# A change to a kernel

A Trainium2 kernel in raw Bass. Each change is traced through the code before it is run; then its result is given, and at the end why.

## The inputs

From the reference program:

~~~python
kernel_name = 'mk_xattn_ffn_d1_seqx_r4_8eb517'
~~~

The reference program's inputs, by name, type and shape:

~~~text
x: float32 [16, 256, 256]
ctx_1024: float32 [16, 256, 256]
L0_xattn_Wq1: float32 [256, 512]
L0_xattn_Wk1: float32 [256, 512]
L0_xattn_Wv1: float32 [256, 512]
L0_xattn_Wk2: float32 [256, 512]
L0_xattn_Wv2: float32 [256, 512]
L0_xattn_Wo: float32 [512, 256]
L0_xattn_bo: float32 [256]
L0_ffn_shared_w1: float32 [512, 256]
L0_ffn_shared_w2: float32 [256, 512]
L0_ffn_expert_w1: float32 [8, 512, 256]
L0_ffn_expert_w2: float32 [8, 256, 512]
L0_ffn_router_w: float32 [8, 256]
L0_ffn_ln_gamma: float32 [256]
L0_ffn_ln_beta: float32 [256]
~~~

## The kernel

This version passes the check below. Parts that the changes do not touch are left out, as marked.

~~~python
from contextlib import ExitStack
import concourse.bass as bass
from concourse import mybir
F32 = mybir.dt.float32
F16 = mybir.dt.float16
F32R = mybir.dt.float32r
I32 = mybir.dt.int32
U32 = mybir.dt.uint32
ALU = mybir.AluOpType
ACT = mybir.ActivationFunctionType
AX = mybir.AxisListType
P = 128
B, T, D = 16, 256, 256
HEADS, DH = 8, 64
INNER = HEADS * DH
KEYS = 2 * T
DC = D // P
IC = INNER // P
# ... lines 19 to 25 stand in the diff
QSCALE = DH ** -0.5
HSCALE = 16.0
RSCALE = 64.0
TILES = B * TB
# ... lines 30 to 38 stand in the diff
TAIL_AT = {0: OT0, 1: WO0, 3: OT1, 4: WO1, 7: HT, 9: ROUTER, 10: UP0, 11: UP1, 14: DOWN}
TAIL = 9
SHARED_Q = 2
PREP = 3
def xattn_ffn(nc, x, ctx_in, wq1, wk1, wv1, wk2, wv2, wo, bo, sw1, sw2, ew1, ew2, router_w, gamma, beta, out):
    rows = nc.dram_tensor("rows", [B * T, 2 * D], F32, kind="Internal").ap()
    with ExitStack() as ctx:
        def sb(name, shape, dt):
            return ctx.enter_context(nc.sbuf_tensor(name, shape, dt))
        def bank(name):
            return ctx.enter_context(nc.psum_tensor(name, [P, 512], F32))
# ... lines 50 to 52 left out
        ident16 = sb("ident16", [P, P], F16)
        ones = sb("ones", [P, P], F32)
# ... lines 55 to 57 left out
        WQ, WK1, WV1, WK2, WV2 = range(5)
        w_hi = sb("w_hi", [P, 5, DC, INNER], F32R)
        w_lo = sb("w_lo", [P, 5, DC, INNER], F32R)
# ... lines 61 to 69 left out
        bo_row = sb("bo_row", [P, D], F32)
        small = sb("small", [P, D], F32)
        rw_hi = sb("rw_hi", [P, DC, E], F16)
        rw_lo = sb("rw_lo", [P, DC, E], F16)
        x_in = sb("x_in", [P, TB, D], F32)
        c_in = sb("c_in", [P, TB, D], F32)
        x1 = sb("x1", [P, TB, D], F32)
# ... lines 77 to 80 left out
        xt_hi = sb("xt_hi", [P, DC, KEYS], F32R)
        xt_lo = sb("xt_lo", [P, DC, KEYS], F32R)
        q_stage = [sb(f"q_stage{i}", [P, 2, 2, T], F16) for i in range(2)]
# ... lines 84 to 90 stand in the diff
        w_half = sb("w_half", [P, 2, FC], F32)
        above = sb("above", [P, 1024], F16)
        under = sb("under", [P, 1024], F16)
        probs = [sb(f"probs{i}", [P, KEYS], F32) for i in range(2)]
# ... lines 95 to 100 stand in the diff
        ot_lo = sb("ot_lo", [P, IC, P], F32R)
        xb = sb("xb", [P, TB, D], F32)
        x2 = sb("x2", [P, TB, D], F32)
# ... lines 104 to 107 left out
        row = sb("row", [P, TB, 2 * D], F32)
        ht = sb("ht", [P, DC, T], F32)
        ht_hi = sb("ht_hi", [P, DC, T], F16)
        ht_lo = sb("ht_lo", [P, DC, T], F16)
        logits = sb("logits", [P, TILES, E], F32)
        th = sb("th", [P, 2, T], F32)
        gate = [sb(f"gate{i}", [P, 2, T], F32) for i in range(2)]
        g_hi = sb("g_hi", [P, FC, T], F16)
# ... lines 116 to 123 stand in the diff
        small_in = sem("small_in")
        rw_in = sem("rw_in")
        gb_in = sem("gb_in")
# ... lines 127 to 133 left out
        c_loaded = sem("c_loaded")
# ... lines 135 to 139 left out
        f_full = sem("f_full")
        f_hi = sem("f_hi")
        f_lo = sem("f_lo")
# ... lines 143 to 147 left out
        half_ready = sem("half_ready")
        half_up_ready = sem("half_up_ready")
        sign_ready = sem("sign_ready")
        tern_ready = sem("tern_ready")
        tern_moved = sem("tern_moved")
# ... lines 153 to 159 left out
        inv_ready = sem("inv_ready")
        normed = sem("normed")
# ... lines 162 to 212 left out
        def at_least(eng, s, value):
            if isinstance(value, int) and value <= 0:
                return
            eng.wait_ge(s, value)
        def slots(eng, body):
            for b in range(-1, 2):
                body(b, b % 2, (b + 1) // 2)
            with eng.Fori(1, B // 2 - 1) as i:
                body(i * 2, 0, i)
                body(i * 2 + 1, 1, i + 1)
            for b in range(B - 2, B + 1):
                body(b, b % 2, (b + 1) // 2)
        def is_static(b):
            return isinstance(b, int)
        def has_front(b):
            return not is_static(b) or b + 1 < B
        def has_attention(b):
            return not is_static(b) or 0 <= b < B
        def has_tail(b):
# ... lines 232 to 237 stand in the diff
                mm = nc.tensor.matmul(o, l, r, start=(n == 0), stop=(n == len(terms) - 1))
            return mm
        x_v = x.rearrange("b (t p) d -> b p t d", p=P)
        c_v = ctx_in.rearrange("b (t p) d -> b p t d", p=P)
        rows_v = rows.rearrange("(b t p) d -> b p t d", p=P, t=TB)
        ew1_v = ew1.rearrange("e (c p) d -> e p c d", p=P)
# ... lines 244 to 252 stand in the diff
        landing = [a.rearrange("p a b -> p (a b)").bitcast(F32) for a in landing]
        diag = probs[0][:, 0:2 * P].rearrange("p (c t) -> p c t", c=DC)
        score_e = probs[0][:, 0:TILES * E].rearrange("p (t e) -> p t e", e=E)
        hot = probs[0][:, TILES * E:2 * TILES * E].rearrange("p (t e) -> p t e", e=E)
        exps = probs[1][:, 0:TILES * E].rearrange("p (t e) -> p t e", e=E)
        incl = probs[1][:, TILES * E:2 * TILES * E].rearrange("p (t e) -> p t e", e=E)
# ... lines 259 to 269 left out
        slot_prob = th[:, 0, 96:96 + SLOTS]
# ... lines 271 to 288 left out
        map_probs = v_st[0][:, :, :, :, :].rearrange("p a b h t -> p (a b h t)")[:, 0:TILES * 2 * SLOTS]\
            .rearrange("p (t g a) -> p t g a", g=2, a=SLOTS)
        diag_all = k_st[1][:, :, :].rearrange("p a b -> p (a b)").bitcast(F32)
        row_scales = k_st[0][:, :, :].rearrange("p a b -> p (a b)").bitcast(F32)\
            .rearrange("p (e d) -> p e d", e=E)
        g_rows = [row[:, 0, :], row[:, 1, :], probs[0][:, :], probs[1][:, :]]
# ... lines 295 to 297 left out
        e_up = [x1[:, 0:2, :].rearrange("p a b -> p (a b)"), x2[:, 0:2, :].rearrange("p a b -> p (a b)")]
        e_tanh = [xb[:, :, :].rearrange("p a b -> p (a b)"), c_in[:, :, :].rearrange("p a b -> p (a b)")]
        e_gate = [o_sb[:, 0, :], o_sb[:, 1, :]]
# ... lines 301 to 306 stand in the diff
            sp.dma_start(x_in[:, :, :], x_v[0]).then_inc(x_loaded, 16)
            sp.dma_start(c_in[:, :, :], c_v[0]).then_inc(c_loaded, 16)
            for n, w in ((WV2, wv2), (WQ, wq1), (WK1, wk1), (WK2, wk2), (WV1, wv1)):
                sp.dma_start(landing[n].rearrange("p (c n) -> p c n", c=DC),
# ... lines 311 to 313 left out
            sp.dma_start(raw_up, sw1.rearrange("(c p) d -> p c d", p=P)).then_inc(raw_loaded, 16)
# ... lines 315 to 318 left out
            sp.wait_ge(tern_ready, 1)
            sp.dma_start(raw_down, sw2.rearrange("(c p) f -> p c f", p=P)).then_inc(raw_loaded, 16)
            sp.wait_ge(prep_full, 1)
            sp.dma_start(small[0:1, :], bo.rearrange("(a n) -> a n", a=1)).then_inc(small_in, 16)
            def body(b, par, e):
                f, t, fp = b + 1, b - 1, 1 - par
                if has_front(b):
                    at_least(sp, tern_ready, f + SHARED_Q)
                    src = (ew1_v if fp == 0 else ew2_v)[bass.ds(e, 1)].rearrange("e p c d -> p (e c) d")
                    sp.dma_start(raw_up if fp == 0 else raw_down, src).then_inc(raw_loaded, 16)
                    if not is_static(b) or f + 1 < B:
                        nb = bass.ds(f + 1, 1)
                        sp.wait_ge(f_full, f * FRONT + SHARED_Q + FC_CTX + 1)
                        sp.dma_start(c_in[:, :, :], c_v[nb].rearrange("b p t d -> p (b t) d")).then_inc(c_loaded, 16)
                        sp.wait_ge(x1_ready, f + 1)
                        sp.dma_start(x_in[:, :, :], x_v[nb].rearrange("b p t d -> p (b t) d")).then_inc(x_loaded, 16)
                    for s in range(2):
                        sp.wait_ge(f_lo, f * SPLIT + Q0 + s + 1)
                        for odd in range(2):
                            for half in range(2):
                                sp.dma_start(q_st[fp][half * DH:(half + 1) * DH, 4 * s + odd:4 * s + odd + 3:2, :, :],
                                             q_stage[s][odd * DH:(odd + 1) * DH, :, :, :]).then_inc(q_stacked[s], 16)
                    for c in range(IC):
                        sp.wait_ge(f_lo, f * SPLIT + K0 + c + 1)
# ... lines 343 to 357 left out
        def _(pool):
            g = nc.gpsimd
            g.memset(ident[:, :], 0.0).then_inc(const_ready, 1)
            g.memset(ident16[:, :], 0.0).then_inc(const_ready, 1)
            g.memset(below16[:, :], 1.0).then_inc(const_ready, 1)
            g.memset(ones[:, :], 1.0).then_inc(const_ready, 1)
            g.memset(ones16[:, :], 1.0).then_inc(const_ready, 1)
            g.memset(minus_half[:, :], -0.5).then_inc(const_ready, 1)
            pool.wait_ge(const_ready, 6)
            for m in (ident, ident16):
                g.affine_select(out=m[:, :], in_=m[:, :], compare_op=ALU.not_equal, fill=1.0, base=0,
# ... lines 369 to 390 stand in the diff
                        pool.wait_ge(gate_ready, t * 2 + j + 1)
                        sc = up_scale[:, E, 2 * j:2 * j + 2].unsqueeze(2).broadcast_to([P, 2, T])
                        g.tensor_tensor(gate[j][:, :, :], gate[j][:, :, :], sc, ALU.mult).then_inc(gated, 1)
                        pool.wait_ge(g_hi_ready, t * 2 + j + 1)
                        g.tensor_tensor(g_lo[:, 2 * j:2 * j + 2, :], gate[j][:, :, :], g_hi[:, 2 * j:2 * j + 2, :],
                                        ALU.subtract).then_inc(g_lo_ready, 1)
                    pool.wait_ge(shared_ready, t + 1)
                    g.tensor_tensor(row[:, :, 0:D], row[:, :, 0:D], x2[:, :, :], ALU.add).then_inc(r_ready, 1)
            slots(pool, body)
            pool.wait_ge(rows_stored, 16 * B)
# ... lines 401 to 416 left out
            def gather(a):
                if a >= RING:
                    pool.wait_ge(e_out, a - RING + 1)
                g.indirect_dma_start(out=g_rows[a % RING], out_offset=None, in_=rows,
                                     in_offset=bass.IndirectOffsetOnAxis(ap=slot_idx[:, a:a + 1], axis=0),
                                     bounds_check=B * T - 1, oob_is_err=False).then_inc(gathered[a % RING], 16)
            for a in range(RING):
                gather(a)
            for a in range(SLOTS):
# ... lines 426 to 428 left out
                g.tensor_tensor(e_res[a % 2], e_yv[a % 2], g_rows[a % RING][:, 0:D], ALU.add).then_inc(e_out, 1)
                pool.wait_ge(e_out, a + 1)
                g.indirect_dma_start(out=out, out_offset=bass.IndirectOffsetOnAxis(ap=slot_idx[:, a:a + 1], axis=0),
                                     in_=e_res[a % 2], in_offset=None,
                                     bounds_check=B * T - 1, oob_is_err=False).then_inc(stored[a % 2], 16)
# ... lines 434 to 438 left out
        def _(act):
            a_ = nc.scalar.activation
            for n in range(5):
                act.wait_ge(weights_in, 16 * 6)
# ... lines 443 to 460 stand in the diff
            a_(shared_row[:, :], TBK[:, 0:D], ACT.Copy).then_inc(prep_free, 1)
            act.wait_ge(gb_in, 32)
# ... lines 463 to 486 stand in the diff
                    act.wait_ge(t_full, t * TAIL + j + 1)
                    a_(ot_hi[:, :, :], TBK[:, :].rearrange("p (c t) -> p c t", c=IC), ACT.Copy)\
                        .then_inc(ot_hi_ready, 1)
                elif j == HT:
                    act.wait_ge(t_full, t * TAIL + j + 1)
                    for c in range(DC):
                        last = a_(ht[:, c, :], tb2[:, c, :], ACT.Identity, bias=gb[:, 1, c:c + 1], scale=gb[:, 0, c:c + 1])
                    last.then_inc(ht_ready, 1)
                    act.wait_ge(ht_ready, t + 1)
                    a_(ht_hi[:, :, :], ht[:, :, :], ACT.Copy).then_inc(h_hi_ready, 1)
                elif j == ROUTER:
                    act.wait_ge(t_full, t * TAIL + j + 1)
                    a_(logits[:, bass.ds(t * TB, TB), :], TBK[:, 0:TB * E].rearrange("p (t e) -> p t e", e=E),
                       ACT.Copy).then_inc(logits_ready, 1)
# ... lines 501 to 506 left out
            def body(b, par, e):
                for u in units_of(b):
                    g = b * UNITS + u
                    if has_front(b) and u - 1 in FRONT_AT:
                        front_hi(b, par, e, FRONT_AT[u - 1])
                    if has_tail(b) and u - 1 in TAIL_AT:
                        tail_act(b, TAIL_AT[u - 1])
                    if (has_attention(b) and not (is_static(b) and b == 0 and u == 0)) or (is_static(b) and b == B and u == 0):
                        act.wait_ge(pt_ready, g)
                        if not (is_static(b) and b == 0 and u < 3):
                            act.wait_ge(pv_done, g - 2)
                        a_(pt_hi[(u + 1) % 2][:, :, :], PT[(u + 1) % 2][:, :].rearrange("p (k i) -> p k i", k=KB),
                           ACT.Copy).then_inc(pt_hi_ready, 1)
                    if has_attention(b):
# ... lines 521 to 534 stand in the diff
                v = S[s][:, 0:DC * P].rearrange("p (c t) -> p c t", c=DC)
                if not (is_static(a) and a < 2):
                    act.wait_ge(e_ht_lo, a - 1)
                for c in range(DC):
                    last = a_(e_htf[s][:, c, :], v[:, c, :], ACT.Identity, bias=gb[:, 1, c:c + 1], scale=gb[:, 0, c:c + 1])
                last.then_inc(e_ht, 1)
                act.wait_ge(e_ht, a + 1)
                if not (is_static(a) and a < 2):
                    act.wait_ge(e_up_full, a - 1)
                a_(e_hth[s], e_htf[s], ACT.Copy).then_inc(e_ht_hi, 1)
            def tanh_and_hi(a, s):
                act.wait_ge(e_u, a + 1)
                a_(e_tanh[s], e_up[s], ACT.Tanh, scale=1.0 / HSCALE).then_inc(e_th, 1)
# ... lines 548 to 550 left out
                a_(e_gh[s], e_gate[s], ACT.Copy).then_inc(e_g_hi, 1)
# ... lines 552 to 565 left out
        def _(dve):
            v = nc.vector
            for n in range(5):
                dve.wait_ge(w_hi_ready, n + 1)
                v.scalar_tensor_tensor(w_lo[:, n, :, :].rearrange("p c n -> p (c n)"), landing[n],
                                       QSCALE if n == WQ else 1.0,
                                       w_hi[:, n, :, :].rearrange("p c n -> p (c n)").bitcast(F32),
                                       ALU.mult, ALU.subtract).then_inc(w_lo_ready, 1)
            dve.wait_ge(w_hi_ready, 6)
            v.tensor_tensor(wo_lo[:, :, :], landing[5].rearrange("p (c n) -> p c n", c=IC),
                            wo_hi[:, :, :].bitcast(F32), ALU.subtract).then_inc(w_lo_ready, 1)
            def quantise(n, e, down, stage):
                cols, width = (DC, FW) if down else (FC, D)
                raw = raw_down if down else raw_up
                if stage == 0:
                    row_scale(n, e, cols, width, raw, down)
                    return
                if stage == 1:
                    dve.wait_ge(half_ready, n * 3 + 3)
                    at_least(dve, f_full, quant_job(n - 1))
                if stage < 3:
                    side = w_half[:, stage - 1, 0:cols].unsqueeze(2).broadcast_to([P, cols, 1024 // cols])
                    dst = (above, under)[stage - 1][:, :].rearrange("p (c d) -> p c d", c=cols)
                    v.tensor_tensor(dst, raw, side, ALU.is_gt if stage == 1 else ALU.is_lt).then_inc(sign_ready, 1)
                    return
                dve.wait_ge(sign_ready, n * 2 + 2)
                v.tensor_tensor(above[:, :], above[:, :], under[:, :], ALU.subtract).then_inc(tern_ready, 1)
            def row_scale(n, e, cols, width, raw, down):
                dve.wait_ge(raw_loaded, (n + 1) * 16)
                v.tensor_reduce(w_abs[:, 0:cols], raw, AX.X, ALU.add, apply_absolute_value=True).then_inc(abs_ready, 1)
                dve.wait_ge(abs_ready, n + 1)
                v.tensor_scalar(w_abs[:, 0:cols], w_abs[:, 0:cols], 1.0 / width, EPS, ALU.mult, ALU.max)\
                    .then_inc(scale_ready, 1)
                dve.wait_ge(scale_ready, n + 1)
                v.tensor_scalar(w_half[:, 0, 0:cols], w_abs[:, 0:cols], 0.5, None, ALU.mult).then_inc(half_ready, 1)
                v.tensor_scalar(w_half[:, 1, 0:cols], w_abs[:, 0:cols], -0.5, None, ALU.mult).then_inc(half_ready, 1)
                dst = (down_scale if down else up_scale)[:, bass.ds(e, 1), 0:cols].rearrange("p a c -> p (a c)")
                v.tensor_scalar(dst, w_abs[:, 0:cols], 1.0 / HSCALE if down else HSCALE / 2, None, ALU.mult)\
# ... lines 604 to 613 stand in the diff
            v.scalar_tensor_tensor(rw_lo[:, :, :].rearrange("p c e -> p (c e)"), TBK[:, 0:DC * E], RSCALE,
                                   rw_hi[:, :, :].rearrange("p c e -> p (c e)"), ALU.mult, ALU.subtract)\
                .then_inc(prep_free, 1)
            for stage in range(4):
                quantise(1, E, True, stage)
            dve.wait_ge(half_ready, 6)
            for c in range(DC):
# ... lines 621 to 637 left out
            def normalise_front(b):
                f = b + 1
                dve.wait_ge(rs1_ready, f + 1)
                for i in range(TB):
                    last = v.tensor_scalar(x1[:, i, :], x_in[:, i, :], mv1[:, i, 0:1], rs1[:, i:i + 1],
                                           ALU.subtract, ALU.mult)
# ... lines 644 to 671 stand in the diff
                    .then_inc(normed, 1)
            def tail_dve(b, j):
                t = b - 1
                if j in (OT0, OT1):
                    dve.wait_ge(ot_hi_ready, t * 2 + (j == OT1) + 1)
                    v.tensor_tensor(ot_lo[:, :, :], TBK[:, :].rearrange("p (c t) -> p c t", c=IC),
                                    ot_hi[:, :, :].bitcast(F32), ALU.subtract).then_inc(ot_lo_ready, 1)
                elif j in (WO0, WO1):
                    i = int(j == WO1)
                    dve.wait_ge(t_full, t * TAIL + j + 1)
                    if i == 0:
                        dve.wait_ge(xb_ready, t + 1)
                        at_least(dve, r_ready, t)
                    v.tensor_tensor(x2[:, i, :], TBK[:, 0:D], xb[:, i, :], ALU.add).then_inc(x2_ready, 1)
# ... lines 686 to 719 left out
            def body(b, par, e):
                for u in units_of(b):
# ... lines 722 to 726 left out
                    if has_front(b) and u - 1 in FRONT_AT:
                        front_lo(b, par, FRONT_AT[u - 1])
                    if has_tail(b) and u - 1 in TAIL_AT:
                        tail_dve(b, TAIL_AT[u - 1])
                    if (has_attention(b) and not (is_static(b) and b == 0 and u == 0)) or (is_static(b) and b == B and u == 0):
                        s = (u + 1) % 2
                        dve.wait_ge(pt_hi_ready, g)
                        v.tensor_tensor(pt_lo[s][:, :, :], PT[s][:, :].rearrange("p (k i) -> p k i", k=KB),
                                        pt_hi[s][:, :, :], ALU.subtract).then_inc(pt_lo_ready, 1)
                    if u % 4 == 1 and ((has_attention(b) and not (is_static(b) and b == 0 and u == 1)) or
                                       (is_static(b) and b == B and u == 1)):
                        normalise_heads(b * 4 + u // 4 - 1, (u // 4 - 1) % 4)
                    if has_front(b):
                        if u == 0:
# ... lines 741 to 750 stand in the diff
                        if u == 7:
                            layernorm_tail(b)
                        if u == 12:
# ... lines 754 to 762 left out
            def spread(ap, shape, axis):
                return ap.unsqueeze(axis).broadcast_to(shape)
            TE = [P, TILES, E]
            dve.wait_ge(logits_ready, B)
# ... lines 767 to 828 left out
            def split_lo(a, s):
                dve.wait_ge(e_ht_hi, a + 1)
                v.tensor_tensor(e_htl[s], e_htf[s], e_hth[s], ALU.subtract).then_inc(e_ht_lo, 1)
            def gate_up(a, s):
                e = dve.value_load(tile_ei[0:1, bass.ds(a, 1)], min_val=0, max_val=E - 1)
                dve.wait_ge(e_up_full, a + 1)
                sc = up_scale[:, bass.ds(e, 1), :].rearrange("p a c -> p (a c)")
                v.tensor_tensor(e_up[s].rearrange("p (c t) -> p c t", c=FC),
                                PT[s][:, :].rearrange("p (c t) -> p c t", c=FC),
                                spread(sc, [P, FC, P], 2), ALU.mult).then_inc(e_u, 1)
                return e
            def gate_out(a, s):
# ... lines 841 to 843 left out
                v.tensor_tensor(e_gl[s], e_gate[s], e_gh[s], ALU.subtract).then_inc(e_g_lo, 1)
            def scale_out(a, s):
                e = dve.value_load(tile_ei[0:1, bass.ds(a, 1)], min_val=0, max_val=E - 1)
# ... lines 847 to 853 stand in the diff
                split_lo(a, 1)
                gate_up(a - 1, 0)
                gate_out(a - 1, 0)
                if not (is_static(a) and a < 2):
# ... lines 858 to 873 left out
            scale_out(SLOTS - 2, 0)
            scale_out(SLOTS - 1, 1)
# ... lines 876 to 896 stand in the diff
            pe.wait_ge(diag_ready, DC)
            pe.wait_ge(prep_free, 2)
            mm(TBK[:, 0:D], ones[:, :], diag[:, :, :], start=True, stop=True).then_inc(prep_full, 1)
            pe.wait_ge(prep_free, PREP)
# ... lines 901 to 938 stand in the diff
                g = b * UNITS + u
                ib, h = u // HEADS, u % HEADS
# ... lines 941 to 944 left out
                if not (is_static(b) and b == 0 and u < 2):
                    pe.wait_ge(probs_ready, g - 1)
                for k in range(2):
                    last = mm(S[u % 2][:, :], q_st[par][:, h, k, ib * P:(ib + 1) * P], k_st[par][:, h, :],
                              start=(k == 0), stop=(k == 1))
                last.then_inc(scores_ready, 1)
            def transpose_probs(g, s, ring):
                pe.wait_ge(probs_ready, g + 1)
                if ring:
                    pe.wait_ge(pt_lo_ready, g - 1)
                for k in range(KB):
                    last = nc.tensor.transpose(PT[s][:, k * P:(k + 1) * P], probs[s][:, k * P:(k + 1) * P], ident[:, :])
                last.then_inc(pt_ready, 1)
            def weigh_values(g, u, par, group, ring):
                h, k = u % HEADS, u // 4
# ... lines 960 to 966 stand in the diff
                    last = mm(o1, pt_lo[u % 2][:, jb, :], v_st[par][:, 0, jb, h, :], start=False, stop=(jb == KB - 1))
                last.then_inc(pv_done, 1)
            def tail_job(b, j):
# ... lines 970 to 974 left out
                at_least(pe, read, count)
                if j in (OT0, OT1):
                    i = int(j == OT1)
                    pe.wait_ge(normed, t * 4 + 2 * i + 2)
# ... lines 979 to 989 left out
                elif j == ROUTER:
                    pe.wait_ge(h_lo_ready, t + 1)
                    for i in range(TB):
                        tok = slice(i * P, (i + 1) * P)
                        last = split_product(TBK[:, i * E:(i + 1) * E],
                                             [(ht_hi[:, c, tok], ht_lo[:, c, tok], rw_hi[:, c, :], rw_lo[:, c, :])
                                              for c in range(DC)])
                elif j in (UP0, UP1):
                    for k in range(2):
                        n = 2 * (j - UP0) + k
                        for c in range(DC):
                            w = up16[:, E, c, n * P:(n + 1) * P]
                            mm(tb2[:, k, :], w, ht_hi[:, c, :], start=(c == 0), stop=False)
                            last = mm(tb2[:, k, :], w, ht_lo[:, c, :], start=False, stop=(c == DC - 1))
                else:
                    pe.wait_ge(g_lo_ready, t * 2 + 2)
                    for i in range(TB):
                        tok = slice(i * P, (i + 1) * P)
                        for c in range(FC):
                            mm(tb2[:, i, :], g_hi[:, c, tok], down16[:, E, c, :], start=(c == 0), stop=False)
                            last = mm(tb2[:, i, :], g_lo[:, c, tok], down16[:, E, c, :], start=False, stop=(c == FC - 1))
                last.then_inc(t_full, 1)
            def body(b, par, e):
                last_slot = is_static(b) and b == B
                for u in units_of(b):
                    g = b * UNITS + u
                    if (has_attention(b) and not (is_static(b) and b == 0 and u == 0)) or (last_slot and u == 0):
                        transpose_probs(g - 1, (u + 1) % 2, not (is_static(b) and g - 1 < 2))
                    if (has_attention(b) and not (is_static(b) and b == 0 and u < 2)) or (last_slot and u < 2):
                        pu = (u - 2) % UNITS
                        pp = par if u >= 2 else 1 - par
                        weigh_values(g - 2, pu, pp, b * 4 + (u - 2) // 4, not (is_static(b) and g - 2 < 8))
                    if u + 1 < UNITS and has_attention(b):
                        scores(b, par, u + 1)
                    elif u + 1 == UNITS and (not is_static(b) or b + 1 < B):
                        scores(b + 1, 1 - par, 0)
                    if has_tail(b) and u in TAIL_AT:
                        tail_job(b, TAIL_AT[u])
                    if has_front(b) and u in FRONT_AT:
                        front_job(b, par, FRONT_AT[u])
            slots(pe, body)
            pe.wait_ge(onehot_ready, 1)
            mm(S[0][:, 0:TILES * E], below16[:, :], hot16, start=True, stop=True)
            mm(S[1][:, 0:TILES * E], ones16[:, :], hot16, start=True, stop=True).then_inc(ranks_ready, 1)
# ... lines 1034 to 1040 stand in the diff
                for i in range(TILES):
                    last = mm(TBK[:, n * 2 * SLOTS:(n + 1) * 2 * SLOTS].rearrange("p (g a) -> p g a", g=2),
                              lane_hot[:, i, :], m[:, i, :, :], start=(i == 0), stop=(i == TILES - 1))
            last.then_inc(slots_ready, 1)
            pe.wait_ge(table_ready, 1)
            def rows_to_columns(a, s, k, n):
                pe.wait_ge(gathered[k], (n + 1) * 16)
                if not (is_static(a) and a < 2):
                    pe.wait_ge(e_ht, a - 1)
                for c in range(DC):
                    last = nc.tensor.transpose(S[s][:, c * P:(c + 1) * P], g_rows[k][:, D + c * P:D + (c + 1) * P],
                                               ident[:, :])
                last.then_inc(e_ht_full, 1)
            def up(a, s):
                e = pe.value_load(tile_ei[0:1, bass.ds(a, 1)], min_val=0, max_val=E - 1)
                pe.wait_ge(e_ht_lo, a + 1)
                if not (is_static(a) and a < 2):
                    pe.wait_ge(e_u, a - 1)
                for n in range(FC):
                    for c in range(DC):
                        w = up16[:, bass.ds(e, 1), c, n * P:(n + 1) * P].rearrange("p a f -> p (a f)")
                        o1 = PT[s][:, n * P:(n + 1) * P]
                        mm(o1, w, e_hth[s][:, c, :], start=(c == 0), stop=False)
                        last = mm(o1, w, e_htl[s][:, c, :], start=False, stop=(c == DC - 1))
                last.then_inc(e_up_full, 1)
            def down(a, s):
                e = pe.value_load(tile_ei[0:1, bass.ds(a, 1)], min_val=0, max_val=E - 1)
                pe.wait_ge(e_g_lo, a + 1)
                if not (is_static(a) and a < 2):
# ... lines 1070 to 1077 stand in the diff
                down(a - 2, 0)
                rows_to_columns(a, 0, k, n)
                up(a, 0)
                down(a - 1, 1)
# ... lines 1082 to 1109 left out
~~~

## The check

Each version is built for the chip and then run in the instruction-level simulator with its race detector on. The run must end, and the outputs must be finite and agree with the reference within bounds. A version can fail by a data race, a semaphore race, a deadlock, NaN or inf, wrong values, a read of memory that it has not written, or a refusal by the build. The simulator fills memory that was never written with NaN and refuses most reads of bytes that still belong to an earlier tile.

## Change 1, to the kernel above

~~~diff
--- before.py
+++ after.py
@@ -19,7 +19,6 @@
 TB = T // P
 KB = KEYS // P
 UNITS = TB * HEADS
-VW = DH + 1
 E, FW = 8, 512
 FC = FW // P
 EPS = 1e-5
@@ -30,9 +29,8 @@
 SLOTS = TILES + E
 RING = 4
 ABSENT = 8192
-FC_CTX, V2, V3, FC_X, Q0, Q1, K0, K1, K2, K3, V0, V1, QUANT = range(13)
-FRONT_AT = {0: FC_CTX, 2: V2, 3: V3, 4: FC_X, 5: Q0, 6: Q1, 7: K0, 8: K1, 9: K2, 10: K3, 11: V0, 12: V1, 14: QUANT}
-QUANTISE_AT = {6: 0, 8: 1, 11: 2, 13: 3}
+FC_CTX, V2, FC_X, V3, Q0, Q1, K0, K1, K2, K3, V0, V1, QUANT = range(13)
+FRONT_AT = {0: FC_CTX, 2: V2, 3: FC_X, 4: V3, 5: Q0, 6: Q1, 7: K0, 8: K1, 9: K2, 10: K3, 11: V0, 12: V1, 14: QUANT}
 FRONT = 13
 SPLIT = 12
 OT0, WO0, OT1, WO1, HT, ROUTER, UP0, UP1, DOWN = range(9)
@@ -84,7 +82,7 @@
         k_stage = [sb(f"k_stage{i}", [P, 2, KEYS], F16) for i in range(2)]
         q_st = [sb(f"q_st{i}", [P, HEADS, 2, T], F16) for i in range(2)]
         k_st = [sb(f"k_st{i}", [P, HEADS, KEYS], F16) for i in range(2)]
-        v_st = [sb(f"v_st{i}", [P, 2, KB, HEADS, VW], F16) for i in range(2)]
+        v_st = [sb(f"v_st{i}", [P, 2, KB, HEADS, DH], F16) for i in range(2)]
         pause = sb("pause", [P, 1], F32)
         w_raw = sb("w_raw", [P, 1024], F32)
         w_abs = sb("w_abs", [P, FC], F32)
@@ -95,6 +93,7 @@
         neg_max = sb("neg_max", [P, 4], F32)
         pt_hi = [sb(f"pt_hi{i}", [P, KB, P], F16) for i in range(2)]
         pt_lo = [sb(f"pt_lo{i}", [P, KB, P], F16) for i in range(2)]
+        sums = sb("sums", [P, UNITS], F32)
         inv_sum = sb("inv_sum", [P, 4], F32)
         o_sb = sb("o_sb", [P, TB, INNER], F32)
         ot_hi = sb("ot_hi", [P, IC, P], F32R)
@@ -116,8 +115,8 @@
         g_lo = sb("g_lo", [P, FC, T], F16)
         S = [bank("S0"), bank("S1")]
         PT = [bank("PT0"), bank("PT1")]
-        O = [bank("O0"), bank("O1")]
-        FB = bank("FB")
+        O = bank("O")
+        FB = [bank("FB0"), bank("FB1")]
         TBK = bank("TBK")
         const_ready = sem("const_ready")
         weights_in = sem("weights_in")
@@ -232,6 +231,10 @@
             return not is_static(b) or b >= 1
         def units_of(b):
             return range(UNITS)
+        def quant_job(n):
+            if is_static(n) and n < SHARED_Q:
+                return n + 1
+            return (n - SHARED_Q) * FRONT + SHARED_Q + QUANT + 1
         def split_product(o, pairs):
             terms = [t for (lh, ll, rh, rl) in pairs for t in ((lh, rh), (lh, rl), (ll, rh))]
             for n, (l, r) in enumerate(terms):
@@ -244,9 +247,9 @@
         ew2_v = ew2.rearrange("e (c p) f -> e p c f", p=P)
         raw_up = w_raw[:, :].rearrange("p (c d) -> p c d", c=FC)
         raw_down = w_raw[:, :].rearrange("p (c f) -> p c f", c=DC)
-        fb2 = FB[:, :].rearrange("p (c t) -> p c t", c=2)
-        fb_heads = FB[:, :].rearrange("p (h d) -> p h d", h=HEADS)
-        fb16 = FB[:, :].bitcast(F16)
+        fb2 = [a[:, :].rearrange("p (c t) -> p c t", c=2) for a in FB]
+        fb_heads = [a[:, :].rearrange("p (h d) -> p h d", h=HEADS) for a in FB]
+        fb16 = [a[:, :].bitcast(F16) for a in FB]
         tb2 = TBK[:, :].rearrange("p (c t) -> p c t", c=2)
         landing = [k_st[0][:, 0:4, :], k_st[0][:, 4:8, :], k_st[1][:, 0:4, :], k_st[1][:, 4:8, :],
                    q_st[1][:, 0:4, :, :].rearrange("p h a t -> p h (a t)"), q_st[1][:, 4:8, :, :].rearrange("p h a t -> p h (a t)")]
@@ -301,6 +304,7 @@
         e_gh = [k_stage[0][:, 0, :], k_stage[0][:, 1, :]]
         e_gl = [k_stage[1][:, 0, :], k_stage[1][:, 1, :]]
         e_yv = [w_raw[:, 0:D], w_raw[:, D:2 * D]]
+        OE = [O[:, 0:D], FB[1][:, 0:D]]
         e_res = [w_raw[:, 2 * D:3 * D], w_raw[:, 3 * D:4 * D]]
         @block.sync
         def _(sp):
@@ -369,22 +373,35 @@
                                 pattern=[[-1, P]], channel_multiplier=1).then_inc(const_ready, 1)
             g.affine_select(out=below16[:, :], in_=below16[:, :], compare_op=ALU.is_gt, fill=0.0, base=0,
                             pattern=[[1, P]], channel_multiplier=-1).then_inc(const_ready, 1)
-            for i in range(2):
-                g.memset(v_st[i][:, 0, :, :, DH:VW], 1.0).then_inc(const_ready, 1)
-                g.memset(v_st[i][:, 1, :, :, DH:VW], 0.0).then_inc(const_ready, 1)
             def body(b, par, e):
-                f, t = b + 1, b - 1
+                f, t, fp = b + 1, b - 1, 1 - par
                 if has_front(b):
                     pool.wait_ge(ve1_ready, f + 1)
                     g.tensor_tensor(rs1[:, :], ve1[:, :], minus_half[:, :], ALU.pow).then_inc(rs1_ready, 1)
+                def compare(stage):
+                    n, down = f + SHARED_Q, fp == 1
+                    cols, raw = (DC, raw_down) if down else (FC, raw_up)
+                    if stage == 0:
+                        pool.wait_ge(half_ready, n * 3 + 3)
+                        pool.wait_ge(f_full, quant_job(n - 1))
+                    side = w_half[:, stage, 0:cols].unsqueeze(2).broadcast_to([P, cols, 1024 // cols])
+                    dst = (above, under)[stage][:, :].rearrange("p (c d) -> p c d", c=cols)
+                    g.tensor_tensor(dst, raw, side, ALU.is_lt if stage else ALU.is_gt).then_inc(sign_ready, 1)
+                if has_front(b) and not has_tail(b):
+                    compare(0)
+                    compare(1)
                 if has_tail(b):
                     pool.wait_ge(xr_loaded, (t + 1) * 16)
                     if is_static(b) and b == 1:
                         pool.wait_ge(prep_free, PREP)
                     g.tensor_tensor(xb[:, :, :], xb[:, :, :], bo_row[:, :].unsqueeze(1).broadcast_to([P, TB, D]),
                                     ALU.add).then_inc(xb_ready, 1)
+                    if has_front(b):
+                        compare(0)
                     pool.wait_ge(ve2_ready, t + 1)
                     g.tensor_tensor(rs2[:, :], ve2[:, :], minus_half[:, :], ALU.pow).then_inc(rs2_ready, 1)
+                    if has_front(b):
+                        compare(1)
                     pool.wait_ge(h_hi_ready, t + 1)
                     g.tensor_tensor(ht_lo[:, :, :], ht[:, :, :], ht_hi[:, :, :], ALU.subtract).then_inc(h_lo_ready, 1)
                     for j in range(2):
@@ -443,18 +460,18 @@
                 a_(w_hi[:, n, :, :], landing[n].rearrange("p (c n) -> p c n", c=DC), ACT.Copy,
                    scale=QSCALE if n == WQ else 1.0).then_inc(w_hi_ready, 1)
             a_(wo_hi[:, :, :], landing[5].rearrange("p (c n) -> p c n", c=IC), ACT.Copy).then_inc(w_hi_ready, 1)
-            def ternary_move(n, e, down):
+            def ternary_move(n, e, down, k):
                 act.wait_ge(f_full, n[0])
                 if down:
                     dst = down16[:, bass.ds(e, 1), :, :].rearrange("p a c d -> p (a c d)")
                 else:
                     dst = up16[:, bass.ds(e, 1), :, :].rearrange("p a c f -> p (a c f)")
-                a_(dst, fb16, ACT.Copy).then_inc(tern_moved, 1)
-            ternary_move((1,), E, False)
+                a_(dst, fb16[k], ACT.Copy).then_inc(tern_moved, 1)
+            ternary_move((1,), E, False, 1)
             act.wait_ge(prep_full, 1)
             tbr = TBK[:, 0:DC * E].rearrange("p (c e) -> p c e", c=DC)
             a_(rw_hi[:, :, :], tbr, ACT.Copy, scale=RSCALE).then_inc(rw_hi_ready, 1)
-            ternary_move((2,), E, True)
+            ternary_move((2,), E, True, 1)
             act.wait_ge(prep_full, 2)
             a_(bo_row[:, :], TBK[:, 0:D], ACT.Copy).then_inc(prep_free, 1)
             act.wait_ge(prep_full, 3)
@@ -463,24 +480,25 @@
             act.wait_ge(half_up_ready, 1)
             def front_hi(b, par, e, j):
                 f, fp = b + 1, 1 - par
+                k = (j + fp) % 2
                 if j == QUANT:
                     ternary_move((f * FRONT + SHARED_Q + QUANT + 1,),
-                                 e, fp == 1)
+                                 e, fp == 1, k)
                     return
                 act.wait_ge(f_full, f * FRONT + SHARED_Q + j + 1)
                 if j in (FC_CTX, FC_X):
                     lo = T if j == FC_CTX else 0
-                    a_(xt_hi[:, :, lo:lo + T], fb2, ACT.Copy).then_inc(f_hi, 1)
+                    a_(xt_hi[:, :, lo:lo + T], fb2[k], ACT.Copy).then_inc(f_hi, 1)
                 elif j in (V0, V1, V2, V3):
                     jb = {V0: 0, V1: 1, V2: 2, V3: 3}[j]
-                    a_(v_st[fp][:, 0, jb, :, 0:DH], fb_heads, ACT.Copy).then_inc(f_hi, 1)
+                    a_(v_st[fp][:, 0, jb, :, 0:DH], fb_heads[k], ACT.Copy).then_inc(f_hi, 1)
                 elif j in (Q0, Q1):
                     at_least(act, q_stacked[j - Q0], f * 64)
-                    a_(q_stage[j - Q0][:, :, 0, :], fb2, ACT.Copy).then_inc(f_hi, 1)
+                    a_(q_stage[j - Q0][:, :, 0, :], fb2[k], ACT.Copy).then_inc(f_hi, 1)
                 else:
                     c = j - K0
                     at_least(act, k_stacked[c % 2], f * 128 + 64 * (c // 2))
-                    a_(k_stage[c % 2][:, 0, :], FB[:, :], ACT.Copy).then_inc(f_hi, 1)
+                    a_(k_stage[c % 2][:, 0, :], FB[k][:, :], ACT.Copy).then_inc(f_hi, 1)
             def tail_act(b, j):
                 t = b - 1
                 if j in (OT0, OT1):
@@ -521,14 +539,15 @@
                         act.wait_ge(max_ready, g + 1)
                         if not (is_static(b) and b == 0 and u < 2):
                             act.wait_ge(pt_ready, g - 1)
-                        a_(probs[u % 2][:, :], S[u % 2][:, :], ACT.Exp, bias=neg_max[:, u % 4:u % 4 + 1])\
+                        a_(probs[u % 2][:, :], S[u % 2][:, :], ACT.Exp, bias=neg_max[:, u % 4:u % 4 + 1],
+                           accum_out=sums[:, u:u + 1])\
                             .then_inc(probs_ready, 1)
             slots(act, body)
             act.wait_ge(dve_step, 2)
             a_(exps, exps, ACT.Exp, scale=1.0 / RSCALE).then_inc(exps_ready, 1)
             for n in range(4):
                 act.wait_ge(rowscale_full, n + 1)
-                a_(row_scales[:, 2 * n:2 * n + 2, :], FB[:, :].rearrange("p (e d) -> p e d", e=2), ACT.Copy)\
+                a_(row_scales[:, 2 * n:2 * n + 2, :], FB[0][:, :].rearrange("p (e d) -> p e d", e=2), ACT.Copy)\
                     .then_inc(rowscale_free, 1)
             def split_ht(a, s):
                 act.wait_ge(e_ht_full, a + 1)
@@ -604,10 +623,6 @@
                     .then_inc(half_ready, 1)
                 if is_static(n) and n == 0:
                     v.tensor_scalar(half_up[:, :], w_abs[:, :], 0.5, None, ALU.mult).then_inc(half_up_ready, 1)
-            def quant_job(n):
-                if is_static(n) and n < SHARED_Q:
-                    return n + 1
-                return (n - SHARED_Q) * FRONT + SHARED_Q + QUANT + 1
             for stage in range(4):
                 quantise(0, E, False, stage)
             dve.wait_ge(rw_hi_ready, 1)
@@ -644,28 +659,29 @@
                 last.then_inc(x1_ready, 1)
             def front_lo(b, par, j):
                 f, fp = b + 1, 1 - par
+                k = (j + fp) % 2
                 if j == QUANT:
                     return
                 n = j
                 dve.wait_ge(f_hi, f * SPLIT + n + 1)
                 if j in (FC_CTX, FC_X):
                     lo = T if j == FC_CTX else 0
-                    v.tensor_tensor(xt_lo[:, :, lo:lo + T], fb2, xt_hi[:, :, lo:lo + T].bitcast(F32), ALU.subtract)\
+                    v.tensor_tensor(xt_lo[:, :, lo:lo + T], fb2[k], xt_hi[:, :, lo:lo + T].bitcast(F32), ALU.subtract)\
                         .then_inc(f_lo, 1)
                 elif j in (V0, V1, V2, V3):
                     jb = {V0: 0, V1: 1, V2: 2, V3: 3}[j]
-                    v.tensor_tensor(v_st[fp][:, 1, jb, :, 0:DH], fb_heads, v_st[fp][:, 0, jb, :, 0:DH], ALU.subtract)\
+                    v.tensor_tensor(v_st[fp][:, 1, jb, :, 0:DH], fb_heads[k], v_st[fp][:, 0, jb, :, 0:DH], ALU.subtract)\
                         .then_inc(f_lo, 1)
                 elif j in (Q0, Q1):
                     s = j - Q0
-                    v.tensor_tensor(q_stage[s][:, :, 1, :], fb2, q_stage[s][:, :, 0, :], ALU.subtract).then_inc(f_lo, 1)
+                    v.tensor_tensor(q_stage[s][:, :, 1, :], fb2[k], q_stage[s][:, :, 0, :], ALU.subtract).then_inc(f_lo, 1)
                 else:
                     s = (j - K0) % 2
-                    v.tensor_tensor(k_stage[s][:, 1, :], FB[:, :], k_stage[s][:, 0, :], ALU.subtract).then_inc(f_lo, 1)
+                    v.tensor_tensor(k_stage[s][:, 1, :], FB[k][:, :], k_stage[s][:, 0, :], ALU.subtract).then_inc(f_lo, 1)
             def normalise_heads(n, k):
-                o4 = O[k % 2][:, 0:4 * VW].rearrange("p (h d) -> p h d", h=4)
+                o4 = O[:, (k % 2) * 4 * DH:(k % 2 + 1) * 4 * DH].rearrange("p (h d) -> p h d", h=4)
                 dve.wait_ge(pv_done, (n + 1) * 4)
-                v.reciprocal(inv_sum[:, :], o4[:, :, DH]).then_inc(inv_ready, 1)
+                v.reciprocal(inv_sum[:, :], sums[:, 4 * k:4 * k + 4]).then_inc(inv_ready, 1)
                 dve.wait_ge(inv_ready, n + 1)
                 dst = o_sb[:, k // 2, (k % 2) * 4 * DH:(k % 2 + 1) * 4 * DH].rearrange("p (h d) -> p h d", h=4)
                 v.tensor_tensor(dst, o4[:, :, 0:DH], inv_sum[:, :].unsqueeze(2).broadcast_to([P, 4, DH]), ALU.mult)\
@@ -741,10 +757,12 @@
                             stats_front(b)
                         if u == 1:
                             variance_front(b)
-                        if u == 3:
+                        if u == 2:
                             normalise_front(b)
-                        if u in QUANTISE_AT:
-                            quantise(b + 1 + SHARED_Q, e, par == 0, QUANTISE_AT[u])
+                        if u == 4:
+                            quantise(b + 1 + SHARED_Q, e, par == 0, 0)
+                        if u == 12:
+                            quantise(b + 1 + SHARED_Q, e, par == 0, 3)
                     if has_tail(b):
                         if u - 1 in TAIL_AT:
                             residual_stats(b, TAIL_AT[u - 1])
@@ -847,7 +865,7 @@
                 dve.wait_ge(e_down_full, a + 1)
                 if not (is_static(a) and a < 2):
                     dve.wait_ge(e_out, a - 1)
-                v.scalar_tensor_tensor(e_yv[s], O[s][:, 0:D], slot_prob[:, bass.ds(a, 1)],
+                v.scalar_tensor_tensor(e_yv[s], OE[s], slot_prob[:, bass.ds(a, 1)],
                                        row_scales[:, bass.ds(e, 1), :].rearrange("p a d -> p (a d)"),
                                        ALU.mult, ALU.mult).then_inc(e_y, 1)
             def round_(a):
@@ -876,21 +894,21 @@
         @block.tensor
         def _(pe):
             mm = nc.tensor.matmul
-            pe.wait_ge(const_ready, 13)
-            def transpose_ternary(n, down):
+            pe.wait_ge(const_ready, 9)
+            def transpose_ternary(n, down, k):
                 pe.wait_ge(tern_ready, n + 1)
                 for i in range(8):
                     outer, inner = (i // DC, i % DC) if down else (i // FC, i % FC)
                     cols, width = (inner * FW + outer * P, FW) if down else (inner * D + outer * P, D)
-                    last = nc.tensor.transpose(fb16[:, i * P:(i + 1) * P], above[:, cols:cols + P], ident16[:, :])
+                    last = nc.tensor.transpose(fb16[k][:, i * P:(i + 1) * P], above[:, cols:cols + P], ident16[:, :])
                 last.then_inc(f_full, 1)
-            transpose_ternary(0, False)
+            transpose_ternary(0, False, 1)
             pe.wait_ge(rw_in, 16)
             for c in range(DC):
                 last = nc.tensor.transpose(TBK[:, c * E:(c + 1) * E], small[0:E, c * P:(c + 1) * P], ident[0:E, 0:E])
             last.then_inc(prep_full, 1)
             pe.wait_ge(tern_moved, 1)
-            transpose_ternary(1, True)
+            transpose_ternary(1, True, 1)
             pe.wait_ge(small_in, 16)
             pe.wait_ge(prep_free, 1)
             mm(TBK[:, 0:D], ones[0:1, :], small[0:1, :], start=True, stop=True).then_inc(prep_full, 1)
@@ -901,38 +919,43 @@
             pe.wait_ge(w_lo_ready, 6)
             def front_job(b, par, j):
                 f, fp = b + 1, 1 - par
+                k = (j + fp) % 2
                 if j == FC_CTX:
+                    at_least(pe, f_lo, f * SPLIT)
+                    pe.wait_ge(c_loaded, (f + 1) * 16)
+                elif j in (V2, Q0):
+                    pe.wait_ge(f_lo, f * SPLIT + j)
+                else:
+                    pe.wait_ge(f_lo, f * SPLIT + j - 1)
+                if j == V2:
                     pe.wait_ge(tern_moved, f + SHARED_Q)
-                    pe.wait_ge(c_loaded, (f + 1) * 16)
-                else:
-                    pe.wait_ge(f_lo, f * SPLIT + j)
                 if j in (FC_CTX, FC_X):
                     if j == FC_X:
                         pe.wait_ge(x1_ready, f + 1)
                     src = c_in if j == FC_CTX else x1
                     for i in range(TB):
                         for c in range(DC):
-                            last = nc.tensor.transpose(fb2[:, c, i * P:(i + 1) * P], src[:, i, c * P:(c + 1) * P],
+                            last = nc.tensor.transpose(fb2[k][:, c, i * P:(i + 1) * P], src[:, i, c * P:(c + 1) * P],
                                                        ident[:, :])
                 elif j in (V0, V1, V2, V3):
                     jb = {V0: 0, V1: 1, V2: 2, V3: 3}[j]
                     w = WV1 if jb < TB else WV2
                     cols = slice(jb * P, (jb + 1) * P)
-                    last = split_product(FB[:, :], [(xt_hi[:, c, cols], xt_lo[:, c, cols], w_hi[:, w, c, :], w_lo[:, w, c, :])
+                    last = split_product(FB[k][:, :], [(xt_hi[:, c, cols], xt_lo[:, c, cols], w_hi[:, w, c, :], w_lo[:, w, c, :])
                                                     for c in range(DC)])
                 elif j in (Q0, Q1):
-                    for k in range(2):
-                        cols = slice((2 * (j - Q0) + k) * P, (2 * (j - Q0) + k + 1) * P)
-                        last = split_product(fb2[:, k, :], [(w_hi[:, WQ, c, cols], w_lo[:, WQ, c, cols],
+                    for n in range(2):
+                        cols = slice((2 * (j - Q0) + n) * P, (2 * (j - Q0) + n + 1) * P)
+                        last = split_product(fb2[k][:, n, :], [(w_hi[:, WQ, c, cols], w_lo[:, WQ, c, cols],
                                                              xt_hi[:, c, 0:T], xt_lo[:, c, 0:T]) for c in range(DC)])
                 elif j == QUANT:
-                    transpose_ternary(f + SHARED_Q, fp == 1)
+                    transpose_ternary(f + SHARED_Q, fp == 1, k)
                     return
                 else:
                     cols = slice((j - K0) * P, (j - K0 + 1) * P)
-                    for k, w in enumerate((WK1, WK2)):
-                        last = split_product(fb2[:, k, :], [(w_hi[:, w, c, cols], w_lo[:, w, c, cols],
-                                                             xt_hi[:, c, k * T:(k + 1) * T], xt_lo[:, c, k * T:(k + 1) * T])
+                    for n, w in enumerate((WK1, WK2)):
+                        last = split_product(fb2[k][:, n, :], [(w_hi[:, w, c, cols], w_lo[:, w, c, cols],
+                                                                xt_hi[:, c, n * T:(n + 1) * T], xt_lo[:, c, n * T:(n + 1) * T])
                                                             for c in range(DC)])
                 last.then_inc(f_full, 1)
             def scores(b, par, u):
@@ -960,7 +983,7 @@
                 if u % 4 == 0 and ring:
                     pe.wait_ge(normed, group - 1)
                 pe.wait_ge(pt_lo_ready, g + 1)
-                o1 = O[k % 2][:, (u % 4) * VW:(u % 4 + 1) * VW]
+                o1 = O[:, h * DH:(h + 1) * DH]
                 for jb in range(KB):
                     mm(o1, pt_hi[u % 2][:, jb, :], v_st[par][:, 0, jb, h, :], start=(jb == 0), stop=False)
                     mm(o1, pt_hi[u % 2][:, jb, :], v_st[par][:, 1, jb, h, :], start=False, stop=False)
@@ -1034,7 +1057,7 @@
             pe.wait_ge(dmat_ready, 1)
             for n in range(4):
                 at_least(pe, rowscale_free, n)
-                mm(FB[:, :], ones[:, :], diag_all[:, n * 512:(n + 1) * 512], start=True, stop=True)\
+                mm(FB[0][:, :], ones[:, :], diag_all[:, n * 512:(n + 1) * 512], start=True, stop=True)\
                     .then_inc(rowscale_full, 1)
             pe.wait_ge(maps_ready, 4)
             for n, m in enumerate((map_ids, map_probs)):
@@ -1070,8 +1093,8 @@
                     pe.wait_ge(e_y, a - 1)
                 for c in range(FC):
                     w = down16[:, bass.ds(e, 1), c, :].rearrange("p a d -> p (a d)")
-                    mm(O[s][:, 0:D], e_gh[s][:, c * P:(c + 1) * P], w, start=(c == 0), stop=False)
-                    last = mm(O[s][:, 0:D], e_gl[s][:, c * P:(c + 1) * P], w, start=False, stop=(c == FC - 1))
+                    mm(OE[s], e_gh[s][:, c * P:(c + 1) * P], w, start=(c == 0), stop=False)
+                    last = mm(OE[s], e_gl[s][:, c * P:(c + 1) * P], w, start=False, stop=(c == FC - 1))
                 last.then_inc(e_down_full, 1)
             def round_(a, k, n):
                 up(a - 1, 1)
~~~

### Trace

1. The hunks in order.
- Constants: `VW` is dropped. FC_X becomes job 2 (unit 3) and V3 job 3 (unit 4). `QUANTISE_AT` is dropped.
- `v_st` shrinks from 65 to 64 columns per head. `sums` [P,16] is added.
- PSUM: `O` goes from two banks to one, and `FB` from one to two.
- `quant_job` is hoisted. `fb2`, `fb_heads` and `fb16` become lists. `OE = [O, FB[1]]` is added.
- Pool: four memsets go. `compare(0)` and `compare(1)` write `above`/`under` and increment `sign_ready`.
- ACT: FB is indexed by `k`, and the Exp gets `accum_out=sums`.
- DVE: FB is indexed by `k`. `normalise_heads` reads halves of `O` and `sums`. `normalise_front` moves to u==2, and quantise keeps only stages 0 and 3, at u 4 and 12.
- PE: `const_ready` 13 becomes 9, waits in `front_job` are rewritten, `o1` is in the single `O`, the row scales use FB[0], and `down` uses `OE`.

2. Constants on Pool: six memsets, two affine selects for the identities and one for `below16` give 9. The old 13 was 9 plus the four removed memsets, so 9 closes.

3. Which FB bank does each job take? `k = (j + fp) % 2`, and fp is f's parity (b=-1: par=1, fp=0, f=0). FRONT is 13, so job number 13f+j has parity (f+j)%2 and banks alternate across bodies. For f=0, FC_CTX uses FB0, V2 uses FB1, FC_X FB0, V3 FB1. For f=1, FC_CTX uses FB1; its previous user was V1 of f=0 (11 is odd), and QUANT of f=0 used FB0.

4. Is each FB bank free when rewritten?
- FC_CTX waits `f_lo` ≥ 12f, so V1 of f-1 is done.
- V2 waits 12f+1 and `tern_moved` ≥ f+2, so the QUANT move is done. For f=0 this is the two prep moves, both from FB1, which V2 takes.
- FC_X waits 12f+1, so FC_CTX is read. V3 waits 12f+2, so V2 is read.
- Q0 waits 12f+4, so FC_X is split. Q1 waits 12f+4, so V3 is read.
- K0 waits 12f+5, and so on; QUANT waits 12f+11, so V0 is read.

Data needs are also met: V2 and V3 take `WV2` on context columns 256..511, ready after FC_CTX. All of these close.

5. FC_X now runs at unit 3 and waits `x1_ready` f+1. DVE produces it at u==2 after `rs1_ready`, which Pool issues first in its body from `ve1_ready` (u==1). No cycle arises. V2's write of `v_st[fp]` follows its own `f_full` at unit 2, behind the last `weigh_values` of that buffer at units 0 and 1; PE matmuls complete in program order according to the Trainium skill's TensorE page.

6. Pool comparisons: are `raw`, `w_half`, `above` and `under` ordered? n = f+2. For f=0, `half_ready` ≥ 9 is met by three increments for each of n=0,1,2, and `quant_job(1)` = 2 means the transpose of n=1 is finished. For f=3, `quant_job(4)` = 2·13+2+12+1 = 41, the QUANT job of f=2. The subtract waits `sign_ready` ≥ 2n+2 = 6 at n=2: four DVE increments from prep plus two from Pool. Could Pool's increments meet the prep waits? `half_ready` ≥ 9 comes only after both prep quantisations on the same DVE queue, whose last subtracts were consumed by transposes. `w_raw` is reloaded only after `tern_ready` f+2, and `w_half` is rewritten only after the previous subtract. These close.

7. Can Pool's new waits deadlock? In a middle body Pool adds `xb`, then waits for DVE u==4. Of Pool's increments in this body, DVE's WO0 at u==2 needs only `xb_ready`, issued before it. `ve2_ready` and `rs2_ready` follow, for `layernorm_tail` at u==7. `compare(1)` precedes the `h_hi_ready` wait, and DVE needs it at u==12. No cycle. In bodies -1 and 0 both compares run at once. Whether Pool takes `is_gt` in this form is something the Trainium skill does not say; Pool already runs elementwise fp32 tensor_tensor here, and these operands are all in SBUF.

8. `sums`: unit u writes column u. Group k reads 4k..4k+3 after `pv_done` (n+1)·4, which depends on those probabilities. The next overwrite of column u is 16 units later and waits `max_ready`, a later DVE increment. Group 3 is read at u==1 of the next body, and column 12 is rewritten at u==12. This closes, and the denominator is the row sum of the same exponentials.

9. `v_st` views: 2·4·8·64 = 4096 elements; `map_probs` needs 32·2·40 = 2560. It fits. PSUM is 2+2+1+2+1 = 8 banks.

10. `O` in a single bank. PE writes `o1 = O[:, h * DH:(h + 1) * DH]`; heads 0-3 take columns 0..255 and heads 4-7 take 256..511. DVE's `o4` uses half k%2, so the columns agree. Each head finishes all matmuls before the next head's start flag clears bits of the bank, and cleared bits leave data, so sums stay right.

11. Is a DVE read of one half ordered against PE writes to the other? The guard is `if u % 4 == 0 and ring: pe.wait_ge(normed, group - 1)`. With b=2, at PE iteration u=6 the call is g=36, pu=4, group=9. The wait is `normed` ≥ 8, meaning groups 0..7 are normalised. Group 8, columns 0..255 of the same bank, is not covered. That spacing suited two banks: group 9 used O[1] while group 8 was read from O[0].

12. Does another semaphore close it? `weigh_values(36)` also waits `pt_lo_ready` ≥ 37. DVE issues that at u=5 (g=37, the split of unit 36), before `normalise_heads(8, 0)` in the same iteration, so it is no proof of the later read. PE's `transpose_probs(37)` at u=6 waits `probs_ready` ≥ 38 and `pt_lo_ready` ≥ 36. Unit 37's exponent needs `max_ready` 38; the lines producing it are left out. `normalise_heads(8,0)` itself waits `pv_done` ≥ 36, given by head 3 in PE iteration 5, and PE can go on directly to head 4. If the maximum is issued at the top of u=5, where the left-out lines 722-726 stand, none of these waits is behind the multiply reading `O`.

13. The early case is plainer: at b=0, g-2 < 8 makes `ring` false, so units 4..7 have no `normed` wait at all, while group 0 is read from the same bank. The PSUM page of the Trainium skill says TensorE writing and VectorE reading one bank × quadrant at once raises a collision even on disjoint columns, and that guards must be by bank. Both accesses cover all 128 partitions, so all quadrants are shared.

14. The remaining place, `OE`: O and FB[1] are separate banks, guarded by `e_y` a-1; rowscale uses FB[0], alternating through `rowscale_free`. Closed.

15. The FB rotation, Pool comparisons and `sums` hold. The one fault is the single `O` bank: PE's next group of heads may write while DVE normalises the last, with a guard one group too loose. The values would be right at byte level, so the remaining doubt is whether the detector works by bank. The forecast is a PSUM bank conflict, met in the first attention body.

Verdict before the run: it fails with a data race (chance of passing: 32 in 100).

### Result

The version was refused by the build.

~~~text
AssertionError: tensor_tensor on nc.gpsimd: is_gt with in0 dt.float32, in1 dt.float32 and out dt.float16 has no Pool-engine datapath: with a floating-point out the Pool engine runs only pow, or add, subtract and mult on floating-point inputs (neuron-cc: NCC_IBIR766 "the Pool engine only supports pow/add/subtract/mult for float TensorTensor", or NCC_IXCG966 / NCC_IXCG083 when in0 is a 32- or 64-bit integer); use nc.vector.tensor_tensor
  line 416, in _: slots(pool, body)
  line 218, in slots: body(b, b % 2, (b + 1) // 2)
  line 391, in body: compare(0)
  line 389, in compare: g.tensor_tensor(dst, raw, side, ALU.is_lt if stage else ALU.is_gt).then_inc(sign_ready, 1)
~~~

## Trying a fix

The build rejects `tensor_tensor` with `is_gt` on `nc.gpsimd` with `in0` and `in1` float32 and `out` float16: with a floating output Pool's `tensor_tensor` runs only pow, add, subtract and mult, the last three on floating inputs. The change brought this about with `compare(stage)`. Its `raw` is a view of `w_raw` and its `side` of `w_half`, both F32; `dst` lies in `above` or `under`, both F16. Body -1 has a front and no tail, so `compare(0)` is reached first and stage 0 picks `is_gt`. `compare(1)` has the same slip with `is_lt`, and so do both calls in the tail branch. Each job needs its two comparisons on an engine that has them, with two `sign_ready` increments between stages 0 and 3. VectorE's `quantise` still holds stages 1 and 2, with their waits; only their calls are missing.

~~~diff
--- before.py
+++ after.py
@@ -375,20 +375,8 @@
                             pattern=[[1, P]], channel_multiplier=-1).then_inc(const_ready, 1)
             def body(b, par, e):
-                f, t, fp = b + 1, b - 1, 1 - par
+                f, t = b + 1, b - 1
                 if has_front(b):
                     pool.wait_ge(ve1_ready, f + 1)
                     g.tensor_tensor(rs1[:, :], ve1[:, :], minus_half[:, :], ALU.pow).then_inc(rs1_ready, 1)
-                def compare(stage):
-                    n, down = f + SHARED_Q, fp == 1
-                    cols, raw = (DC, raw_down) if down else (FC, raw_up)
-                    if stage == 0:
-                        pool.wait_ge(half_ready, n * 3 + 3)
-                        pool.wait_ge(f_full, quant_job(n - 1))
-                    side = w_half[:, stage, 0:cols].unsqueeze(2).broadcast_to([P, cols, 1024 // cols])
-                    dst = (above, under)[stage][:, :].rearrange("p (c d) -> p c d", c=cols)
-                    g.tensor_tensor(dst, raw, side, ALU.is_lt if stage else ALU.is_gt).then_inc(sign_ready, 1)
-                if has_front(b) and not has_tail(b):
-                    compare(0)
-                    compare(1)
                 if has_tail(b):
                     pool.wait_ge(xr_loaded, (t + 1) * 16)
@@ -397,10 +385,6 @@
                     g.tensor_tensor(xb[:, :, :], xb[:, :, :], bo_row[:, :].unsqueeze(1).broadcast_to([P, TB, D]),
                                     ALU.add).then_inc(xb_ready, 1)
-                    if has_front(b):
-                        compare(0)
                     pool.wait_ge(ve2_ready, t + 1)
                     g.tensor_tensor(rs2[:, :], ve2[:, :], minus_half[:, :], ALU.pow).then_inc(rs2_ready, 1)
-                    if has_front(b):
-                        compare(1)
                     pool.wait_ge(h_hi_ready, t + 1)
                     g.tensor_tensor(ht_lo[:, :, :], ht[:, :, :], ht_hi[:, :, :], ALU.subtract).then_inc(h_lo_ready, 1)
@@ -762,4 +746,8 @@
                         if u == 4:
                             quantise(b + 1 + SHARED_Q, e, par == 0, 0)
+                        if u == 6:
+                            quantise(b + 1 + SHARED_Q, e, par == 0, 1)
+                        if u == 9:
+                            quantise(b + 1 + SHARED_Q, e, par == 0, 2)
                         if u == 12:
                             quantise(b + 1 + SHARED_Q, e, par == 0, 3)
~~~

Every comparison now runs on VectorE at u 6 and 9, between stages 0 and 3, so the count for `sign_ready` stays 2n+2 and the wait on the previous transpose still guards `above`. The new slots bring little deadlock risk. The refusal hid the doubt of steps 11 to 13: with one `O` bank, PE may write one half while VectorE normalises the other. If the race detector works by bank, this version fails there, which weighs more than the repair's own risk. Chance of passing: 27 in 100.

The patched version failed with a data race.

~~~text
PsumBankConflict: PSUM bank conflict (core 0): DVE READ(O) and the earlier PE WRITE(O) both use PSUM bank 4, partitions 0-31, and nothing orders them: the earlier instruction is PE instruction #257 and engine DVE is only synchronized with PE instructions through #232. Two engines may not access one 2048-byte PSUM bank within the same 32-partition quadrant at the same time, reads included and whether or not their bytes overlap (here partitions 0-127 on PE and 0-127 on DVE): the bank is one single-ported RAM per partition and the hardware does not arbitrate. On trn2 the NEFF runs to completion and NRT reports TRAINIUM_NC_ERROR_TYPE_PSUM_COLLISION (NRT_EXEC_COMPLETED_WITH_ERR, code 1004), a colliding read can return corrupted data and a colliding Activation or DVE write is mostly dropped; measured for every pairing of a PE write, an Activation read or write and a DVE read or write in one block, clean across quadrants and across banks. Order the two with a semaphore wait, or put them on different banks. (neuron-cc's scheduler fences such pairs, in a pass concourse does not run; Tile seri
~~~

### A second try, on top of the first

The first fault is gone: the build accepts the comparisons, and the race it hid shows. DVE reads `O`, bank 4, while PE instruction #257 has written it; DVE is synchronized with PE only through #232. The message is cut after its advice. Steps 11 to 13 found this race. `normalise_heads(n, k)` waits `pv_done` ≥ 4(n+1), then reads one half of `O`; PE may meanwhile start group n+1 in the other half. The guard asks `normed` ≥ group - 1, and nothing while `ring` is false, so units 4 to 7 of b=0 have none. Two banks allowed that; the change's single bank does not. Group `group` needs all `group` earlier groups normalised, from group 1 on. All eight banks are taken, so a second bank is no remedy, and a wait keeps the layout.

~~~diff
--- before.py
+++ after.py
@@ -969,6 +969,6 @@
             def weigh_values(g, u, par, group, ring):
                 h, k = u % HEADS, u // 4
-                if u % 4 == 0 and ring:
-                    pe.wait_ge(normed, group - 1)
+                if u % 4 == 0:
+                    at_least(pe, normed, group)
                 pe.wait_ge(pt_lo_ready, g + 1)
                 o1 = O[:, h * DH:(h + 1) * DH]
~~~

PE and DVE now take turns on `O`: `pv_done` hands a finished group over, and `normed` hands the bank back before the next start. A deadlock is unlikely: at u%4 == 1 the printed waits ahead of `normalise_heads` need only PE work up to that iteration, and the new wait falls one iteration later. `at_least` skips group 0. The risk left is a further hidden fault, such as the earlier `normalise_front` against readers of `x1` in left-out lines, or `accum_out`. Chance of passing: 71 in 100.

The patched version passed the check.

The pass confirms the closing of the bank race and, with it, the comparisons on VectorE; the patched version was not run on a chip. For the check the patch cures both faults, and with one `O` bank the added order is needed. It gives up the move of the comparisons to Pool and the overlap of PE's next group with the normalising of the last. No run tested the slots u 6 and 9 apart from others. These slots serve the jobs of the slotted bodies only: the comparisons of the two preparation jobs run on VectorE before them, so the first try's "Every comparison" at u 6 and 9 says too much.

## Why change 1 failed

The rule that decides the refusal comes from the build's message: with a floating-point output, Pool's `tensor_tensor` has pow, add, subtract and mult, and no comparison. Before the change the comparisons were protected by their engine, since `quantise` stages 1 and 2 issue them as `v.tensor_tensor`.

The second fault has its own rule, from the PSUM page of the Trainium skill: two engines must be kept apart by bank and quadrant, whatever columns they touch. Before the change the two `O` banks took alternate groups, so a guard one group looser was enough.

On a chip. The build refuses this version, so no program exists and nothing reaches a chip.

The trace in hindsight. Step 7 went wrong. It looked at the right instruction and asked whether Pool takes `is_gt`, then passed on with "Pool already runs elementwise fp32 tensor_tensor here". The printed Pool `tensor_tensor` calls of the kernel before the change use only `ALU.pow`, `ALU.add`, `ALU.mult` and `ALU.subtract`, so they gave no support for a comparison. The open question was then dropped. Step 15 states that the Pool comparisons hold and that the single `O` bank is the one fault; the refusal contradicts both.

Steps 11 to 13 were borne out by the run after the first try: the data race of the verdict was real, but the refusal stood in front of it. Step 15's remaining doubt, whether the detector works by bank, is settled by that run: it does, by bank and quadrant. In the patched version PE waits `normed` ≥ 9 at g=36, where the change left 8, and units 4 to 7 of b=0 are covered too.

To carry over. When a `tensor_tensor` moves from `nc.vector` to `nc.gpsimd`, check its ALU operator and its input and output dtypes against what Pool accepts before tracing any semaphore. Existing Pool calls with other operators do not vouch for a comparison. When two PSUM banks become one, count again every guard that relied on the alternation.
